# A change to a kernel

A Trainium2 kernel in raw Bass. Each change is traced through the code before it is run; then its result is given, and at the end why.

## The inputs

The reference program's inputs, by name, type and shape:

~~~text
L0_attn_a_x: float32 [32, 256, 128]
L0_attn_a_mu_x: float32 [128]
L0_attn_a_W_x1: float32 [128, 160]
L0_attn_a_W_x2: float32 [128, 5, 32]
L0_attn_a_x_bias: float32 [5, 128]
L0_attn_a_W_r: float32 [128, 64]
L0_attn_a_W_w1: float32 [128, 64]
L0_attn_a_W_w2: float32 [64, 64]
L0_attn_a_b_w2: float32 [64]
L0_attn_a_W_k: float32 [128, 64]
L0_attn_a_W_v: float32 [128, 128]
L0_attn_a_W_g: float32 [128, 128]
L0_attn_a_u: float32 [16, 4]
L0_attn_a_gn_w: float32 [128]
L0_attn_a_gn_b: float32 [128]
L0_attn_a_W_o: float32 [128, 128]
L0_attn_b_wq: float32 [128, 128]
L0_attn_b_bq: float32 [128]
L0_attn_b_wk: float32 [128, 128]
L0_attn_b_bk: float32 [128]
L0_attn_b_wv: float32 [128, 128]
L0_attn_b_bv: float32 [128]
L0_attn_b_wg: float32 [128, 128]
L0_attn_b_bg: float32 [128]
L0_attn_b_wo: float32 [128, 128]
L0_attn_b_bo: float32 [128]
L0_attn_b_wd: float32 [16, 128]
L0_attn_b_bd: float32 [16]
L0_attn_b_gamma: float32 [128]
L0_attn_b_beta: float32 [128]
L0_ffn_router_w: float32 [8, 128]
L0_ffn_w1: float32 [8, 128, 512]
L0_ffn_b1: float32 [8, 512]
L0_ffn_w2: float32 [8, 512, 128]
L0_ffn_b2: float32 [8, 128]
L1_attn_a_A: float32 [128, 128]
L1_attn_a_B_w: float32 [128, 128]
L1_attn_a_C_w: float32 [128, 128]
L1_attn_a_D: float32 [128]
L1_attn_b_Wr: float32 [1024, 128]
L1_attn_b_br: float32 [1024]
L1_attn_b_Wk: float32 [1024, 128]
L1_attn_b_bk: float32 [1024]
L1_attn_b_Wv: float32 [1024, 128]
L1_attn_b_bv: float32 [1024]
L1_attn_b_Wo: float32 [128, 1024]
L1_attn_b_bo: float32 [128]
L1_attn_b_time_decay: float32 [1024]
L1_attn_b_U: float32 [1024]
L1_ffn_w1: float32 [128, 512]
L1_ffn_b1: float32 [512]
L1_ffn_w2: float32 [512, 128]
L1_ffn_b2: float32 [128]
~~~

## The kernel

This version passes the check below. Parts that the changes do not touch are left out, as marked.

~~~python
import concourse.bass as bass
from concourse import mybir
from contextlib import ExitStack
import numpy as np
F32 = mybir.dt.float32
F16 = mybir.dt.float16
BF16 = mybir.dt.bfloat16
U32 = mybir.dt.uint32
ALU = mybir.AluOpType
ACT = mybir.ActivationFunctionType
AX = mybir.AxisListType
P = 128
D = 128
T = 256
B = 32
# ... lines 16 to 69 left out
def at_least(eng, sem, v):
    if not (isinstance(v, int) and v <= 0):
        eng.wait_ge(sem, v)
def sems(nc, ctx, stage, names):
    named = {n: ctx.enter_context(nc.semaphore(stage + n)) for n in names.split()}
# ... lines 75 to 119 left out
def stage_ffn(nc, k, tag, w1, b1, w2, b2rep, out=None, arrive=None, loads=()):
    HID = w1.shape[1]
    NJ = HID // P
    with ExitStack() as ctx:
        s = sems(nc, ctx, tag, "ln_tick ln_rstd turned xT_ready up_done gelu_done down_done bias_done res_done stored")
        ps = lambda name, shape: ctx.enter_context(nc.psum_tensor(tag + name, shape, F32))
# ... lines 126 to 146 left out
        def _(dve):
# ... lines 148 to 152 left out
            def residual(g, slot):
                dve.wait_ge(s["down_done"], g + 1)
# ... lines 155 to 177 left out
        def _(pe):
# ... lines 179 to 192 left out
            def down(g, slot, wait):
# ... lines 194 to 201 left out
                m.then_inc(s["down_done"], 1)
# ... lines 203 to 209 left out
        def _(act):
# ... lines 211 to 215 left out
            def gelu(g, slot, wait):
                for j in range(NJ):
                    act.wait_ge(s["up_done"], g * NJ + j + 1)
                    if wait and j == 0:
                        act.wait_ge(s["down_done"], g)
# ... lines 221 to 231 left out
def stage_rwkv(nc, k, tag, w, x_in, arrive, loads):
    with ExitStack() as ctx:
        s = sems(nc, ctx, tag, "pre zero ln_tick ln_rstd shift_done xn_done turned xT_ready delta_done xm_done low_done low_out "
                 "mus_done dm_done xi_done tw_done tw_out w_done ew_done dec_done k_done k_out r_done r_out vv_done vv_out "
                 "gate_done th_done gg_done v_done kv_done scan_done rs_done ruk_done c_done cv_done oc_done sq_done "
                 "norm log_done y0_done n_done nT_done nt_out z_done y_done res_done")
        ps = lambda name, shape: ctx.enter_context(nc.psum_tensor(tag + name, shape, F32))
        sb = lambda name, shape, dt=F32: ctx.enter_context(nc.sbuf_tensor(tag + name, shape, dt))
        vp = ps("vp", [P, 2, GW])
        bank = ps("bank", [P, 5, GW])
# ... lines 242 to 254 left out
        S = sb("S", [P, VQ, 2, T + 1])
# ... lines 256 to 282 left out
        BANK = {"m0": 0, "m1": 1, "m2": 2, "m3": 3, "m4": 0, "w": 0, "vv": 1, "gate": 2, "c": 3, "low0": 3,
                "turn": 4, "nT": 4, "y": 4, "low1": 0}
        at = {name: bank[:, b, :] for name, b in BANK.items()}
# ... lines 286 to 294 left out
        def _(dve):
# ... lines 296 to 300 left out
            def moments(p):
                base, u = p * MOMENTS, p % 2
                if p == 4:
                    dve.wait_ge(x_in, 48)
                at_least(dve, s["ln_tick"], base)
                at_least(dve, s["shift_done"], p - 1)
                for i in range(GT):
                    nc.vector.bn_stats(k.stats[:, i, :], k.X[:, p * GT + i, :]).then_inc(s["ln_tick"], 1)
                dve.wait_ge(s["ln_tick"], base + GT)
                mean_e, dev_e, mean_o, dev_o = (k.stats[:, :, j] for j in (1, 2, 4, 5))
                nc.vector.tensor_tensor(k.diff[:], mean_e, mean_o, ALU.subtract).then_inc(s["ln_tick"], 1)
                nc.vector.scalar_tensor_tensor(out=k.dev[:], in0=dev_e, scalar=D * LN_EPS, in1=dev_o, op0=ALU.add, op1=ALU.add)\
                    .then_inc(s["ln_tick"], 1)
                nc.vector.tensor_tensor(mean[:, u, :], mean_e, mean_o, ALU.add).then_inc(s["ln_tick"], 1)
                dve.wait_ge(s["ln_tick"], base + GT + 1)
                nc.vector.scalar_tensor_tensor(out=k.diff[:], in0=k.diff[:], scalar=D / 4, in1=k.diff[:], op0=ALU.mult, op1=ALU.mult)\
                    .then_inc(s["ln_tick"], 1)
                dve.wait_ge(s["ln_tick"], base + GT + 4)
                nc.vector.tensor_tensor(k.dev[:], k.dev[:], k.diff[:], ALU.add).then_inc(s["ln_tick"], 1)
                nc.vector.tensor_scalar(mean[:, u, :], mean[:, u, :], -0.5, None, ALU.mult).then_inc(s["ln_tick"], 1)
                dve.wait_ge(s["ln_tick"], base + GT + 5)
                nc.vector.tensor_scalar(vareps[:, u, :], k.dev[:], 1.0 / D, None, ALU.mult).then_inc(s["ln_tick"], 1)
# ... lines 323 to 356 left out
            def gate(p):
                dve.wait_ge(s["th_done"], p + 1)
                at_least(dve, s["z_done"], p - 2)
                nc.vector.scalar_tensor_tensor(out=gg[:, p % 3, :], in0=th[:], scalar=1.0, in1=at["gate"],
                                               op0=ALU.add, op1=ALU.mult).then_inc(s["gg_done"], 1)
# ... lines 362 to 381 left out
            def gated(p):
                dve.wait_ge(s["nt_out"], p + 1)
                dve.wait_ge(s["gg_done"], p + 1)
                at_least(dve, s["y_done"], p)
                nc.vector.tensor_tensor(z[:], nt[:], gg[:, p % 3, :], ALU.mult).then_inc(s["z_done"], 1)
            def residual(p):
                dve.wait_ge(s["y_done"], p + 1)
                xg = k.X[:, p * GT:(p + 1) * GT, :].rearrange("p a b -> p (a b)")
                nc.vector.tensor_tensor(xg, at["y"], xg, ALU.add).then_inc(s["res_done"], 1)
            for g in range(-3, NG + 2):
# ... lines 392 to 419 left out
                if has(g + 3):
                    moments(g + 3)
                if has(g + 1):
                    gate(g + 1)
# ... lines 424 to 427 left out
        def _(pool):
            nc.gpsimd.memset(S[:, :, :, 0:1], 0.0)
            nc.gpsimd.memset(xT[:, :, :, 0:1], 0.0).then_inc(s["zero"], 1)
            def inverse(p):
                u = p % 2
                pool.wait_ge(s["ln_tick"], (p + 1) * MOMENTS)
                at_least(pool, s["xn_done"], p - 1)
                nc.gpsimd.tensor_tensor(rstd[:, u, :], vareps[:, u, :], k.neg_half[:], ALU.pow).then_inc(s["ln_rstd"], 1)
                pool.wait_ge(s["ln_rstd"], p + 1)
                nc.gpsimd.tensor_tensor(shift[:, u, :], mean[:, u, :], rstd[:, u, :], ALU.mult).then_inc(s["shift_done"], 1)
# ... lines 438 to 451 left out
            for g in range(-3, NG + 1):
# ... lines 453 to 466 left out
                if has(g + 3):
                    inverse(g + 3)
        @block.tensor
        def _(pe):
# ... lines 471 to 523 left out
            def gate(p):
                pe.wait_ge(s["xi_done"], 3 * p + 3)
                nc.tensor.matmul(at["gate"], lhsT=w["a_wg"][:], rhs=xi[:, 4, :], start=True, stop=True).then_inc(s["gate_done"], 1)
# ... lines 527 to 540 left out
            def out(p):
# ... lines 542 to 546 left out
                mm.then_inc(s["y_done"], 1)
# ... lines 548 to 566 left out
            for g in range(-3, NG + 2):
# ... lines 568 to 579 left out
                if has(g + 1):
# ... lines 581 to 584 left out
                    gate(g + 1)
# ... lines 586 to 594 left out
        def _(act):
            act.wait_ge(s["pre"], 3)
            act.wait_ge(s["zero"], 1)
            def root(p):
                nc.scalar.preload_act_table_set("natural_log_exp_and_others")
                act.wait_ge(s["norm"], NORM * p + 1)
                nc.scalar.activation(lnv[:], ss[:], ACT.Ln, scale=1.0 / VD, bias=epsc[:, 0:1]).then_inc(s["log_done"], 1)
                act.wait_ge(s["log_done"], p + 1)
                at_least(act, s["n_done"], p)
                nc.scalar.activation(y0[:], lnv[:], ACT.Exp, scale=-0.5).then_inc(s["y0_done"], 1)
# ... lines 605 to 617 left out
            def affine(p):
                act.wait_ge(s["nT_done"], p + 1)
                at_least(act, s["z_done"], p)
                nc.scalar.activation(nt[:], at["nT"], ACT.Identity, scale=gw[:, 0:1], bias=gw[:, 1:2]).then_inc(s["nt_out"], 1)
# ... lines 622 to 625 left out
            def decay(p):
# ... lines 627 to 630 left out
                nc.scalar.activation(dec[:, p % 2, :], ew[:], ACT.Exp, scale=-1.0).then_inc(s["dec_done"], 1)
            def gate(p):
                act.wait_ge(s["gate_done"], p + 1)
                at_least(act, s["gg_done"], p)
                nc.scalar.activation(th[:], at["gate"], ACT.Tanh, scale=0.5).then_inc(s["th_done"], 1)
# ... lines 636 to 640 left out
            def layernorm(p):
                u = p % 2
                act.wait_ge(s["shift_done"], p + 1)
                at_least(act, s["turned"], p - 1)
                for i in range(GT):
                    mm = nc.scalar.activation(k.xn[:, u, i, :], k.X[:, p * GT + i, :], ACT.Identity, scale=rstd[:, u, i:i + 1],
# ... lines 647 to 656 left out
            for g in range(-3, NG + 1):
# ... lines 658 to 664 left out
                if has(g - 1):
                    root(g - 1)
                if has(g + 1):
                    key(g + 1)
                    decay(g + 1)
                    gate(g + 1)
# ... lines 671 to 696 left out
def retention_project(nc, k, tag, w, scr, VO, XM):
    with ExitStack() as ctx:
# ... lines 699 to 701 left out
        ps = lambda name, shape: ctx.enter_context(nc.psum_tensor(tag + name, shape, F32))
# ... lines 703 to 715 left out
        gate = sb("gate", [P, 2, GW])
# ... lines 717 to 720 left out
        def _(dve):
# ... lines 722 to 731 left out
            def work(g, slot, i):
# ... lines 733 to 737 left out
                nc.vector.scalar_tensor_tensor(out=gate[:, slot, :], in0=th[:], scalar=1.0, in1=gateb[:], op0=ALU.add,
# ... lines 739 to 753 left out
        def _(act):
# ... lines 755 to 759 left out
            def normalise(g, slot):
                at_least(act, s["turned"], g - 1)
                for i in range(GT):
                    n = g * GT + i
                    mm = nc.scalar.activation(k.xn[:, slot, i, :], k.X[:, n, :], ACT.Identity, scale=k.rstd_all[:, n:n + 1],
                                              bias=k.shift_all[:, n:n + 1])
                mm.then_inc(s["xn_done"], 1)
            def gates(g):
                act.wait_ge(s["g_done"], g + 1)
                at_least(act, s["gate_done"], g)
                nc.scalar.activation(th[:], gp[:], ACT.Tanh, scale=0.5, bias=hbg[:, 0:1])
                nc.scalar.activation(gateb[:], gp[:], ACT.Identity, bias=w["c_bg"][:, 0:1]).then_inc(s["th_done"], 1)
            def split(g, slot, i):
# ... lines 773 to 781 left out
            for g in range(NG):
# ... lines 783 to 787 left out
                split(g, g % 2, g // 2)
# ... lines 789 to 815 left out
        def _(sp):
            def store(g, slot):
# ... lines 818 to 820 left out
                nc.sync.dma_start(scr["gate"][:, at], gate[:, slot, :]).then_inc(out_sem[slot], 16)
# ... lines 822 to 830 left out
def retention_decay(nc, k, tag, w, scr, XM, LD, Qm):
    with ExitStack() as ctx:
        s = sems(nc, ctx, tag, "pre mm th e ld ldd back parts r_out biased")
        BL = B * HB // P
        ps = ctx.enter_context(nc.psum_tensor(tag + "ps", [HB, B], F32))
# ... lines 836 to 841 left out
        part = sb("part", [P, 4, BL, P], F16)
# ... lines 843 to 851 left out
        def _(act):
            act.wait_ge(s["pre"], 2)
            act.wait_ge(s["mm"], 1)
            nc.scalar.activation(t[:], ps[:], ACT.Tanh, scale=0.5 / T, bias=hb[:, 0:1]).then_inc(s["th"], 1)
            act.wait_ge(s["th"], 1)
            nc.scalar.activation(t[:], t[:], ACT.Exp, scale=-4 * LN2, bias=ec[:, 0:1]).then_inc(s["e"], 1)
            act.wait_ge(s["e"], 1)
            nc.scalar.preload_act_table_set("natural_log_exp_and_others")
            nc.scalar.activation(t[:], t[:], ACT.Ln, scale=-1.0, bias=1.0).then_inc(s["ld"], 1)
        @block.sync
        def _(sp):
# ... lines 863 to 869 left out
            for r in range(4):
                sp.wait_ge(s["parts"], 6)
                nc.sync.dma_start(scr["aug"][r].rearrange("(l b) h q -> (b h) l q", l=BL), part[:, r]).then_inc(s["r_out"], 16)
            sp.wait_ge(s["r_out"], 64)
        @block.vector
        def _(dve):
# ... lines 876 to 884 left out
            for r in range(2):
                dve.wait_ge(s["parts"], r + 1)
                nc.vector.tensor_copy(part[:, 2 * r], full[:, r]).then_inc(s["parts"], 1)
            for r in range(2):
                dve.wait_ge(s["parts"], r + 3)
                nc.vector.tensor_tensor(part[:, 2 * r + 1], full[:, r], part[:, 2 * r], ALU.subtract).then_inc(s["parts"], 1)
def retention_attend(nc, k, tag, w, scr, VO, LD, Qm, mv):
    with ExitStack() as ctx:
# ... lines 893 to 897 left out
        ps = lambda name, shape: ctx.enter_context(nc.psum_tensor(tag + name, shape, F32))
# ... lines 899 to 903 left out
        misc = ps("misc", [P, 4, P])
# ... lines 905 to 947 left out
        def _(pe):
# ... lines 949 to 958 left out
            def turn_max(i, u):
# ... lines 960 to 963 left out
                nc.tensor.transpose(misc[0:2 * HB, 0, :], M[:, u % 2, :], k.ident[:]).then_inc(s["mt_done"], 1)
# ... lines 965 to 992 left out
            def turn_back(b, more):
# ... lines 994 to 996 left out
                for qt in range(2):
                    pe.wait_ge(s["on_done"], 2 * b + qt + 1)
                    m = nc.tensor.transpose(misc[:, 1 + qt, :], O[:, qt].rearrange("p h d -> p (h d)"), k.ident[:])
# ... lines 1000 to 1032 left out
        def _(dve):
# ... lines 1034 to 1043 left out
            def negate(i, u):
# ... lines 1045 to 1050 left out
                nc.vector.tensor_scalar(MT[:, u % 2, :], misc[0:2 * HB, 0, :], -1.0, None, ALU.mult).then_inc(s["neg_done"], 1)
# ... lines 1052 to 1089 left out
        def _(act):
            def decay(b, u, h):
                if h == 0:
                    at_least(act, s["dmul_done"], HB * (b - 1))
                nc.scalar.activation(Dm[:, u % 2, h, :], w["c_pos"][:], ACT.Exp, scale=LD[:, bass.ds(b * HB + h, 1)]).then_inc(s["dexp"], 1)
# ... lines 1095 to 1099 left out
            def place(b):
                act.wait_ge(s["o_done"], b + 1)
                act.wait_ge(s["vs_done"], b + 1)
                nc.scalar.copy(VO[:, bass.ds(b * 2, 2), :], misc[:, 1:3, :]).then_inc(s["vo_done"], 1)
# ... lines 1104 to 1153 left out
def retention_finish(nc, k, tag, w, scr, VO, mv):
    with ExitStack() as ctx:
        NS = 4
        s = sems(nc, ctx, tag, "mm dm sqd var ve rst ab gin0 gin1 gin2 gin3 za_done z_done y_done res_done nh")
        gin = [s[f"gin{u}"] for u in range(NS)]
        ps = lambda name, shape: ctx.enter_context(nc.psum_tensor(tag + name, shape, F32))
# ... lines 1160 to 1170 left out
        gate = sb("gate", [P, NS, GW])
# ... lines 1172 to 1175 left out
        def _(sp):
            for g in range(NG):
                at_least(sp, s["z_done"], g - NS + 1)
                nc.sync.dma_start(gate[:, g % NS, :], scr["gate"][:, g * GW:(g + 1) * GW]).then_inc(gin[g % NS], 16)
        @block.tensor
        def _(pe):
# ... lines 1182 to 1184 left out
            for g in range(NG):
# ... lines 1186 to 1190 left out
                m.then_inc(s["y_done"], 1)
        @block.vector
        def _(dve):
# ... lines 1194 to 1208 left out
            def apply(g):
                dve.wait_ge(s["za_done"], g + 1)
                dve.wait_ge(gin[g % NS], 16 * (g // NS + 1))
                at_least(dve, s["y_done"], g - 1)
                nc.vector.tensor_tensor(z[:, g % 2, :], za[:, g % 2, :], gate[:, g % NS, :], ALU.mult).then_inc(s["z_done"], 1)
            def residual(g):
                dve.wait_ge(s["y_done"], g + 1)
# ... lines 1216 to 1230 left out
        def _(act):
            act.wait_ge(s["ab"], 4)
            for g in range(NG):
                at_least(act, s["z_done"], g - 1)
                for b in range(2):
                    at = 2 * g + b
                    mm = nc.scalar.activation(za[:, g % 2, b * T:(b + 1) * T], VO[:, 2 * at:2 * at + 2, :].rearrange("p a q -> p (a q)"),
                                              ACT.Identity, scale=a[:, at:at + 1], bias=sh[:, at:at + 1])
                mm.then_inc(s["za_done"], 1)
def retention_scratch(nc):
    d = lambda name, shape, dt=F32: nc.dram_tensor(name, shape, dt).ap()
    return {"q": d("q_d", [HG, 3 * HD, HG, TOK], F16), "k": d("k_d", [HG, 3 * HD, HG, TOK], F16), "gate": d("gate_d", [P, TOK]),
            "ld": d("ld_d", [B, HB]), "aug": d("aug_d", [4, B, HB, P], F16)}
def stage_wkv(nc, k, tag, w):
# ... lines 1245 to 1253 left out
    with ExitStack() as ctx:
        s = sems(nc, ctx, tag, "ln_tick ln_rstd turned xT_ready mixed k_done kw_done r_done v_done cb_done ca_done tr_done y_done "
# ... lines 1256 to 1258 left out
        ps = lambda name, shape: ctx.enter_context(nc.psum_tensor(tag + name, shape, F32))
# ... lines 1260 to 1267 left out
        part = sb("part", [P, 3, 2, T])
# ... lines 1269 to 1307 left out
        def _(dve):
# ... lines 1309 to 1336 left out
            def mixes(g, slot, i, wait):
# ... lines 1338 to 1344 left out
                nc.vector.scalar_tensor_tensor(out=mix[:, slot, i, :, :, 1:P], in0=two(xT[:, :, 1:T - 1]), scalar=EPS[n],
                                               in1=two(part[:, i, :, 1:T - 1]), op0=ALU.mult, op1=ALU.add).then_inc(s["mixed"], 1)
                nc.vector.scalar_tensor_tensor(out=mix[:, slot, i, :, :, 0], in0=xT[:, :, 0:T:T - 1],
                                               scalar=EPS[n], in1=part[:, i, :, 0:T:T - 1],
# ... lines 1349 to 1387 left out
            def residual(g):
                dve.wait_ge(s["y_done"], (g + 1) * UN)
# ... lines 1390 to 1429 left out
        def _(pool):
            nc.gpsimd.memset(xT[:, :, 0:1], 0.0)
            nc.gpsimd.memset(low[:], math.log(DOWN))
            nc.gpsimd.memset(part[:, :, :, T - 1:T], 1.0).then_inc(s["pre_p"], 1)
# ... lines 1434 to 1465 left out
        def _(pe):
# ... lines 1467 to 1485 left out
            def gate(n, m, slot):
                at_least(pe, s["ev_done"], n)
                project(rv[:], 0, "b_wr", m, slot).then_inc(s["r_done"], 1)
# ... lines 1489 to 1516 left out
            def out(n, m, free):
# ... lines 1518 to 1524 left out
                mm.then_inc(s["y_done"], 1)
            def slot(g, n, m, u, begun=UN, ended=0):
                was = lambda lag: u if m >= lag else 1 - u
                of = lambda lag: (g if m >= lag else g - 1, n - lag, (m - lag) % UN)
                if begun >= 1 and ended < 2:
                    gate(*of(1)[1:], was(1))
# ... lines 1531 to 1565 left out
        def _(act):
            act.wait_ge(s["pre_p"], 1)
            def evac(g, wait):
# ... lines 1569 to 1572 left out
                for i, n in enumerate("rkv"):
                    mm = nc.scalar.activation(part[:, i, :, 0:T - 1], seq(gt[:])[:, :, 1:T], ACT.Copy, scale=1.0 - EPS[n], bias=1.0)
# ... lines 1575 to 1582 left out
            def gate(n, m):
                act.wait_ge(s["r_done"], n + 1)
                at_least(act, s["d_done"], n - 3)
                nc.scalar.activation(er[:, m % 4, :], rv[:], ACT.Exp, scale=-1.0).then_inc(s["er_done"], 1)
# ... lines 1587 to 1594 left out
            def recip(n, m):
                act.wait_ge(s["d_done"], n + 1)
                nc.scalar.activation(lnd[:, m % 2, :], dt_[:, m % 2, :], ACT.Ln, scale=DOWN).then_inc(s["log_done"], 1)
                act.wait_ge(s["log_done"], n + 1)
                at_least(act, s["rec_done"], n - 1)
                nc.scalar.activation(y0[:, m % 2, :], lnd[:, m % 2, :], ACT.Exp, scale=-1.0, bias=low[:, 0:1]).then_inc(s["y0_done"], 1)
            def back(n, m):
                act.wait_ge(s["tr_done"], n + 1)
                at_least(act, s["y_done"], n - 1)
# ... lines 1604 to 1609 left out
            def slot(g, n, m, begun=UN, ended=0):
                if begun >= 4 and ended < 5 and place(m + UN - 4)[2] == 0:
                    carry_attention(n - 4, (m - 4) % UN)
                if begun >= 1 and ended < 2:
                    gate(n - 1, (m - 1) % UN)
# ... lines 1615 to 1642 left out
QB = 4
NQ = B // QB
SL = NE * CAP
NCH = 5
CH = SL // NCH
QW = QB * CAP
RB = P // NE
def stage_route(nc, k, tag, w, xn_d, val_d, idx_d):
    with ExitStack() as ctx:
        s = sems(nc, ctx, tag, "ln_tick ln_rstd xn_done turned xT_ready logits stored0 stored1 soft exp_done rows work top0 top1 out")
        ps = lambda name, shape: ctx.enter_context(nc.psum_tensor(tag + name, shape, F32))
# ... lines 1654 to 1690 left out
        def _(dve):
            def moments(g, u):
                at_least(dve, s["ln_tick"], g * MOMENTS)
                at_least(dve, s["xn_done"], (g - 1) * GT)
                for i in range(GT):
                    nc.vector.bn_stats(k.stats[:, i, :], k.X[:, g * GT + i, :]).then_inc(s["ln_tick"], 1)
                dve.wait_ge(s["ln_tick"], g * MOMENTS + GT)
                mean_e, dev_e, mean_o, dev_o = (k.stats[:, :, j] for j in (1, 2, 4, 5))
                nc.vector.tensor_tensor(k.diff[:], mean_e, mean_o, ALU.subtract).then_inc(s["ln_tick"], 1)
                nc.vector.scalar_tensor_tensor(out=k.dev[:], in0=dev_e, scalar=D * LN_EPS, in1=dev_o, op0=ALU.add, op1=ALU.add)\
                    .then_inc(s["ln_tick"], 1)
                nc.vector.tensor_tensor(mean[:, u, :], mean_e, mean_o, ALU.add).then_inc(s["ln_tick"], 1)
                dve.wait_ge(s["ln_tick"], g * MOMENTS + GT + 1)
                nc.vector.scalar_tensor_tensor(out=k.diff[:], in0=k.diff[:], scalar=D / 4, in1=k.diff[:], op0=ALU.mult, op1=ALU.mult)\
                    .then_inc(s["ln_tick"], 1)
                dve.wait_ge(s["ln_tick"], g * MOMENTS + GT + 4)
                nc.vector.tensor_tensor(k.dev[:], k.dev[:], k.diff[:], ALU.add).then_inc(s["ln_tick"], 1)
                nc.vector.tensor_scalar(mean[:, u, :], mean[:, u, :], 0.5, None, ALU.mult).then_inc(s["ln_tick"], 1)
                dve.wait_ge(s["ln_tick"], g * MOMENTS + GT + 5)
                nc.vector.tensor_scalar(vareps[:, u, :], k.dev[:], 1.0 / D, None, ALU.mult).then_inc(s["ln_tick"], 1)
# ... lines 1711 to 1718 left out
            moments(0, 0)
            for u in range(2):
                moments(u + 1, 1 - u)
                normalise(u, u, False)
            for i in range(1, NG // 2):
                for u in range(2):
                    g = i * 2 + u
                    if g + 1 < NG:
                        moments(g + 1, 1 - u)
# ... lines 1728 to 1773 left out
                for i in range(GT):
                    mm = nc.tensor.transpose(turn[:, slot, i * P:(i + 1) * P], k.xn[:, slot, i, :], k.ident[:])
                mm.then_inc(s["turned"], 1)
            def logits(g, slot):
                pe.wait_ge(s["xT_ready"], g + 1)
                for i in range(GT):
                    mm = nc.tensor.matmul(lg[:, g * GT + i, :], lhsT=xT[:, slot, i * P:(i + 1) * P], rhs=w["m_router"][:],
                                          start=True, stop=True)
                mm.then_inc(s["logits"], 1)
            turn_in(0, 0, False)
            turn_in(1, 1, False)
            for i in range(0, NG // 2 - 1):
                for u in range(2):
                    g = i * 2 + u
                    logits(g, u)
                    turn_in(g + 2, u, True)
            logits(NG - 2, 0)
            logits(NG - 1, 1)
            pe.wait_ge(s["soft"], 5)
            for r in range(2):
                for h in range(2):
                    mm = nc.tensor.transpose(rows[:, r, h * P:(h + 1) * P],
                                             sc[:, h, r * RB:(r + 1) * RB, :].rearrange("p b e -> p (b e)"), k.ident[:])
            mm.then_inc(s["rows"], 1)
        @block.scalar
        def _(act):
            def evac(g, slot, wait):
                act.wait_ge(s["turned"], g + 1)
                if wait:
                    act.wait_ge(s["logits"], g - 1)
                nc.scalar.copy(xT[:, slot, :], turn[:, slot, :]).then_inc(s["xT_ready"], 1)
            evac(0, 0, False)
            evac(1, 1, False)
            for i in range(1, NG // 2):
                for u in range(2):
                    evac(i * 2 + u, u, True)
            act.wait_ge(s["soft"], 2)
            nc.scalar.activation(ex[:], dl[:], ACT.Exp).then_inc(s["exp_done"], 1)
# ... lines 1812 to 1818 stand in the diff
        hid = ps("hid", [P, 2, 512])
        yp = ps("yp", [P, 2, 512])
        tok = sb("tok", [P, 2])
        steps = sb("steps", [P, T])
        both = sb("both", [B, 2, SL])
        cols = sb("cols", [CH, 2, NCH, B])
        xs = sb("xs", [P, 2, 2 * QB, D])
        xh = sb("xh", [P, 2, 2 * QB, D], F16)
        xl = sb("xl", [P, 2, 2 * QB, D], F16)
        ir = sb("ir", [P, 2, QB, SL])
        oh = sb("oh", [P, 2, 2, SL], F16)
        xg = sb("xg", [P, 2, NE, QB, CAP])
        hT = sb("hT", [P, 2, NJH, QW])
        yT = sb("yT", [P, 2, QB, NE, CAP])
        YS = 3
        ys = sb("ys", [CH, YS, 3, NCH, D], BF16)
        rest = sb("rest", [CH, YS, NCH, D])
        sel = sb("sel", [CH, QB, NCH, T], BF16)
        W2 = 2 * QB
        st = sb("st", [P, W2, 6])
        diff = sb("diff", [P, W2])
        dev = sb("dev", [P, W2])
        vareps = sb("vareps", [P, W2])
        neg_half = sb("neg_half", [P, W2])
        AHEAD = W2 + 7
        stage = (s["stage0"], s["stage1"])
# ... lines 1845 to 1852 stand in the diff
        for unit in range(8):
            take_place(("g", 0, unit))
        for q in range(NQ + 1):
            for e in range(NE):
                for unit in GATHERS[e] if q + 1 < NQ else ():
                    take_place(("g", q + 1, unit))
                if q > 0 and e in TURNS:
                    take_place(("t", q - 1, TURNS[e], 0))
                    take_place(("t", q - 1, TURNS[e], 1))
                if q > 0 and e in OUTS:
                    take_place(("o", q - 1, OUTS[e]))
        bank = lambda *unit: ring[unit] % 4
        @block.sync
        def _(sp):
            def load(q, slot):
                if q >= 2:
                    sp.wait_ge(s["misc"], ring["g", q - 2, 7] + 1)
                nc.sync.dma_start(xs[:, slot, :, :], xn_d[bass.ds(q * 2 * QB, 2 * QB), :, :].rearrange("a p d -> p a d"))\
                    .then_inc(stage[slot], 16)
                nc.sync.dma_start(ir[:, slot, :, :].rearrange("p b s -> p (b s)"),
                                  idx_d[bass.ds(q * QB * NE, QB * NE), :].rearrange("r c -> (r c)").partition_broadcast(P))\
                    .then_inc(stage[slot], 16)
            for q in range(4):
                load(q, q % 2)
                if q == 1:
                    for i, d in enumerate((val_d, idx_d)):
                        nc.sync.dma_start(both[:, i, :], d.rearrange("(b e) c -> b (e c)", e=NE)).then_inc(s["slots"], 16)
            for i in range(2, NQ // 2):
                for u in range(2):
                    load(i * 2 + u, u)
            begin_loads(nc, arrive, loads)
            sp.wait_ge(s["slots"], 32)
            for u in range(2):
                sp.wait_ge(stage[u], 32 * (NQ // 2))
            sp.wait_ge(arrive, 16 * len(loads))
        @block.gpsimd
        def _(pool):
            nc.gpsimd.iota(tok[:], pattern=[[P, 2]], base=0, channel_multiplier=1,
                           allow_small_or_imprecise_dtypes=True).then_inc(s["const"], 1)
            nc.gpsimd.iota(steps[:], pattern=[[1, T]], base=0, channel_multiplier=0,
                           allow_small_or_imprecise_dtypes=True).then_inc(s["const"], 1)
            nc.gpsimd.memset(neg_half[:], -0.5).then_inc(s["root"], 1)
            pool.wait_ge(s["root"], 1)
            def inverse(q):
                at = slice(q * W2, (q + 1) * W2)
                pool.wait_ge(s["ahead"], AHEAD * (q + 1))
                nc.gpsimd.tensor_tensor(k.rstd_all[:, at], vareps[:], neg_half[:], ALU.pow).then_inc(s["root_done"], 1)
                pool.wait_ge(s["root_done"], q + 1)
                nc.gpsimd.tensor_tensor(k.shift_all[:, at], k.mean_neg[:, at], k.rstd_all[:, at], ALU.mult).then_inc(s["shift_done"], 1)
            def low_part(q, slot):
                pool.wait_ge(s["high"], q + 1)
                nc.gpsimd.tensor_tensor(xl[:, slot], xs[:, slot], xh[:, slot], ALU.subtract).then_inc(s["low"], 1)
            def rest_parts(q, b):
                n = q * QB + b
                pool.wait_ge(s["misc_free"], ring["t", q, b, 1] + 1)
                nc.gpsimd.tensor_copy(ys[:, n % YS, 1], rest[:, n % YS]).then_inc(s["mid_part"], 1)
                pool.wait_ge(s["mid_part"], n + 1)
                nc.gpsimd.tensor_tensor(ys[:, n % YS, 2], rest[:, n % YS], ys[:, n % YS, 1], ALU.subtract).then_inc(s["last_part"], 1)
            low_part(0, 0)
            low_part(1, 1)
# ... lines 1913 to 1920 stand in the diff
                    low_part(q + 2, q % 2)
# ... lines 1922 to 1928 stand in the diff
            dve.wait_ge(s["const"], 2)
            def onehot(q, slot, b):
                if b == 0:
                    dve.wait_ge(stage[slot], 16 * (q - slot) + 32)
                for h in range(2):
                    nc.vector.tensor_scalar(oh[:, b % 2, h, :], ir[:, slot, b, :], tok[:, h:h + 1], None,
                                            ALU.is_equal).then_inc(s["onehot"], 1)
            def take(q, unit):
                b, er = unit // 2, unit % 2
                dve.wait_ge(s["misc"], ring["g", q, unit] + 1)
                n = NE // 2
                nc.vector.tensor_copy(xg[:, q % 2, er * n:(er + 1) * n, b, :],
                                      misc[:, bank("g", q, unit), 0:n * CAP]
                                      .rearrange("p (e c) -> p e c", e=n)).then_inc(s["misc_free"], 1)
            def y_out(q, e):
                dve.wait_ge(s["down_done"], q * NE + e + 1)
                if e == 0 and q >= 2:
                    dve.wait_ge(s["misc"], ring["t", q - 2, QB - 1, 1] + 1)
                nc.vector.tensor_scalar(yT[:, q % 2, :, e, :], yp[:, e % 2, 0:QW].rearrange("p (b c) -> p b c", b=QB),
                                        w["m_b2"][:, e:e + 1], None, ALU.add).then_inc(s["y_done"], 1)
            def select(q, b):
                if q > 0:
                    dve.wait_ge(s["misc"], ring["o", q - 1, b] + 1)
                for c in range(NCH):
                    nc.vector.tensor_scalar(sel[:, b, c, :], steps[0:CH, :], cols[:, 1, c, bass.ds(q * QB + b, 1)], None, ALU.is_equal)\
                        .then_inc(s["sel_done"], 1)
            def turned(q, b, part):
                n = q * QB + b
                c0, c1 = split[part]
                dve.wait_ge(s["misc"], ring["t", q, b, part] + 1)
                if part == 0 and n >= YS:
                    dve.wait_ge(s["misc"], ring["o", (n - YS) // QB, (n - YS) % QB] + 1)
                    dve.wait_ge(s["last_part"], n - YS + 1)
# ... lines 1962 to 1970 stand in the diff
            def out(q, b):
# ... lines 1972 to 1987 stand in the diff
                nc.vector.scalar_tensor_tensor(out=dev[:], in0=dev_e, scalar=D * LN_EPS, in1=dev_o, op0=ALU.add, op1=ALU.add)\
                    .then_inc(s["ahead"], 1)
                nc.vector.tensor_tensor(k.mean_neg[:, at], mean_e, mean_o, ALU.add).then_inc(s["ahead"], 1)
                dve.wait_ge(s["ahead"], base + 1)
                nc.vector.scalar_tensor_tensor(out=diff[:], in0=diff[:], scalar=D / 4, in1=diff[:], op0=ALU.mult, op1=ALU.mult)\
                    .then_inc(s["ahead"], 1)
                dve.wait_ge(s["ahead"], base + 4)
                nc.vector.tensor_tensor(dev[:], dev[:], diff[:], ALU.add).then_inc(s["ahead"], 1)
                nc.vector.tensor_scalar(k.mean_neg[:, at], k.mean_neg[:, at], -0.5, None, ALU.mult).then_inc(s["ahead"], 1)
                dve.wait_ge(s["ahead"], base + 5)
                nc.vector.tensor_scalar(vareps[:], dev[:], 1.0 / D, None, ALU.mult).then_inc(s["ahead"], 1)
            def quad(q):
                u = q % 2
# ... lines 2001 to 2023 stand in the diff
                    onehot(0, 0, unit // 2 + 1)
                take(0, unit)
            dve.wait_ge(s["cols_ps"], 1)
            nc.vector.tensor_copy(cols[:].rearrange("p i c b -> p (i c b)"), yp[0:CH, 0, 0:2 * NCH * B]).then_inc(s["cols"], 1)
# ... lines 2028 to 2035 stand in the diff
                at_least(pe, s["misc_free"], ring[unit] - 3)
            def gather(q, unit):
                b, er = unit // 2, unit % 2
                slot = q % 2
                n = NE // 2 * CAP
                if unit == 0:
                    pe.wait_ge(s["low"], q + 1)
                pe.wait_ge(s["onehot"], 2 * (QB * q + b + 1))
                free("g", q, unit)
                for h in range(2):
                    for i, part in enumerate((xh, xl)):
                        mm = nc.tensor.matmul(misc[:, bank("g", q, unit), 0:n], lhsT=part[:, slot, 2 * b + h, :],
                                              rhs=oh[:, b % 2, h, er * n:(er + 1) * n], start=(h + i == 0), stop=(h + i == 2))
                mm.then_inc(s["misc"], 1)
            def turn(q, b, part):
                if b == 0 and part == 0:
                    pe.wait_ge(s["y_done"], (q + 1) * NE)
                free("t", q, b, part)
                c0, c1 = split[part]
                for c in range(c0, c1):
                    mm = nc.tensor.transpose(misc[0:CH, bank("t", q, b, part), (c - c0) * D:(c - c0 + 1) * D],
                                             yT[:, q % 2, b, :, :].rearrange("p e c -> p (e c)")[:, c * CH:(c + 1) * CH], k.ident[:])
                mm.then_inc(s["misc"], 1)
            def scatter(q, b):
# ... lines 2060 to 2066 stand in the diff
                        for c in range(NCH):
                            mm = nc.tensor.matmul(misc[:, bank("o", q, b), h * D:(h + 1) * D], lhsT=sel[:, b, c, h * P:(h + 1) * P],
                                                  rhs=ys[:, n % YS, part, c, :], start=(part == 0 and c == 0),
                                                  stop=(part == 2 and c == NCH - 1))
                mm.then_inc(s["misc"], 1)
            def up(q, slot, e, j, later):
                c = e * NJH + j
                if e == 0 and j == 0:
                    pe.wait_ge(s["misc_free"], ring["g", q, 7] + 1)
                if later or c >= 2:
                    pe.wait_ge(s["gelu_done"], q * NE * NJH + c - 1)
                nc.tensor.matmul(hid[:, c % 2, 0:QW], lhsT=w["m_w1"][:, e, j * P:(j + 1) * P],
                                 rhs=xg[:, slot, e, :, :].rearrange("p b c -> p (b c)"), start=True, stop=True)\
                    .then_inc(s["up_done"], 1)
            def down(q, e, j, later):
                pe.wait_ge(s["gelu_done"], q * NE * NJH + e * NJH + j + 1)
                if j == 0 and (later or e >= 2):
                    pe.wait_ge(s["y_done"], q * NE + e - 1)
                mm = nc.tensor.matmul(yp[:, e % 2, 0:QW], lhsT=w["m_w2"][:, e, j, :], rhs=hT[:, e % 2, j, :],
                                      start=(j == 0), stop=(j == NJH - 1))
                if j == NJH - 1:
                    mm.then_inc(s["down_done"], 1)
            def quad(q):
                u = q % 2
                if q == 0:
                    for j in range(NJH):
                        up(q, u, 0, j, False)
                for e in range(NE):
                    for unit in GATHERS[e] if q + 1 < NQ else ():
                        gather(q + 1, unit)
                    if q > 0 and e in TURNS:
                        turn(q - 1, TURNS[e], 0)
                        turn(q - 1, TURNS[e], 1)
                    if q > 0 and e in OUTS:
                        scatter(q - 1, OUTS[e])
                    for j in range(NJH if q < NQ else 0):
                        if e + 1 < NE:
                            up(q, u, e + 1, j, True)
                        elif q + 1 < NQ:
                            up(q + 1, 1 - u, 0, j, True)
                        down(q, e, j, q > 0)
            for unit in range(8):
                gather(0, unit)
            pe.wait_ge(s["slots"], 32)
            for i in range(2):
                for c in range(NCH):
                    at = (i * NCH + c) * B
                    mm = nc.tensor.transpose(yp[0:CH, 0, at:at + B], both[:, i, c * CH:(c + 1) * CH], k.ident[0:B, 0:B])
            mm.then_inc(s["cols_ps"], 1)
            pe.wait_ge(s["cols"], 1)
            for q in range(NQ + 1):
                quad(q)
        @block.scalar
        def _(act):
            def high_part(q, slot):
                act.wait_ge(stage[slot], 16 * (q - slot) + 32)
                nc.scalar.copy(xh[:, slot], xs[:, slot]).then_inc(s["high"], 1)
            def quad(q, u, first, last):
                for e in range(NE):
                    if e == 3 and not last:
                        high_part(q + 2, u)
                    for j in range(NJH):
                        c = e * NJH + j
                        act.wait_ge(s["up_done"], q * NE * NJH + c + 1)
                        if j == 0 and (not first or e >= 2):
# ... lines 2132 to 2137 stand in the diff
            quad(1, 1, False, False)
            for i in range(1, NQ // 2 - 1):
                for u in range(2):
# ... lines 2141 to 2146 stand in the diff
def stage_rnn_ffn(nc, k, tag, w, w1, b1, w2, b2rep, arrive, loads):
    CK = GW // B
    NC = T // CK
    HALF = NG // 2
    HID = w1.shape[1]
    NJ = HID // P
    UN = 2 * NJ
    HW = GW // 2
    with ExitStack() as ctx:
        s = sems(nc, ctx, tag, "xn_done zero turned xT_ready seeded p_done h_done kept scaled direct y_done res_done "
                 "ln_tick ln_rstd fturned fx_ready up_done gelu_done down_done bias_done fres_done")
        ps = lambda name, shape: ctx.enter_context(nc.psum_tensor(tag + name, shape, F32))
        sb = lambda name, shape: ctx.enter_context(nc.sbuf_tensor(tag + name, shape, F32))
        turn = ps("turn", [P, 2, 2, GT, P])
        rec = ps("rec", [P, 2, GW])
        fy = ps("fy", [P, 2, GW])
        hid = turn[:, 0].rearrange("p a b c -> p a (b c)")
        fturn = turn[:, 1, 0]
        y = turn[:, 1, 1]
        xT = sb("xT", [P, B, T])
        H = sb("H", [P, B, T])
        ring = sb("ring", [P, 2, CK, B])
        xd = sb("xd", [P, 2, GT, D])
        fxT = sb("fxT", [P, 2, GW])
        hT = sb("hT", [P, 2, NJ, GW])
        SEEDS = 4
        SC = CK // SEEDS
        C0 = HALF
        OUT_AT = (5, 6, 7, 8)
        TURN_AT = 10
        END = C0 + NG + 3
        block = ctx.enter_context(nc.Block())
        place = lambda n: (n % HALF * GT, n // HALF)
        group = lambda n: k.X[:, 2 * place(n)[0] + place(n)[1]:2 * (place(n)[0] + GT - 1) + place(n)[1] + 1:2, :]
        @block.sync
        def _(sp):
            begin_loads(nc, arrive, loads)
            sp.wait_ge(arrive, 16 * len(loads))
        @block.vector
        def _(dve):
# ... lines 2187 to 2194 left out
            def residual(n):
                dve.wait_ge(s["y_done"], n + 1)
# ... lines 2197 to 2206 left out
            def ffn_residual(n):
                dve.wait_ge(s["down_done"], n + 1)
# ... lines 2209 to 2225 left out
        def _(pool):
# ... lines 2227 to 2234 left out
            def keep(c):
                pool.wait_ge(s["h_done"], (c + 1) * CK)
                nc.gpsimd.tensor_copy(H[:, :, c * CK:(c + 1) * CK].rearrange("p b t -> p t b"), ring[:, c % 2]).then_inc(s["kept"], 1)
# ... lines 2238 to 2240 left out
            nc.gpsimd.memset(ring[:, 1, CK - 1, :], 0.0).then_inc(s["zero"], 1)
# ... lines 2242 to 2252 left out
        def _(pe):
# ... lines 2254 to 2268 left out
            def step(c, t):
# ... lines 2270 to 2274 left out
                prev = ring[:, c % 2, t - 1, :] if t else ring[:, 1 - c % 2, CK - 1, :]
                nc.tensor.matmul(rec[:, c % 2, t * B:(t + 1) * B], lhsT=w["r_a"][:], rhs=prev, start=False, stop=True,
                                 skip_group_check=True).then_inc(s["p_done"], 1)
            def out(n, i):
# ... lines 2279 to 2286 left out
                if i == GT - 1:
                    m.then_inc(s["y_done"], 1)
# ... lines 2289 to 2301 left out
            def down(n, u):
# ... lines 2303 to 2309 left out
                if u == UN - 1:
                    m.then_inc(s["down_done"], 1)
# ... lines 2312 to 2334 left out
        def _(act):
# ... lines 2336 to 2340 left out
            def step(c, t):
# ... lines 2342 to 2345 left out
                nc.scalar.activation(ring[:, c % 2, t, :], rec[:, c % 2, t * B:(t + 1) * B], ACT.Tanh).then_inc(s["h_done"], 1)
# ... lines 2347 to 2351 left out
            def gelu(n, u):
                j, half = u // 2, u % 2
                if u == 0:
                    at_least(act, s["down_done"], n - 1)
# ... lines 2356 to 2510 left out
~~~

## The check

Each version is built for the chip and then run in the instruction-level simulator with its race detector on. The run must end, and the outputs must be finite and agree with the reference within bounds. A version can fail by a data race, a semaphore race, a deadlock, NaN or inf, wrong values, a read of memory that it has not written, or a refusal by the build. The simulator fills memory that was never written with NaN and refuses most reads of bytes that still belong to an earlier tile. The race detector takes semaphore waits and drains, with what follows from them, as order. Queue order serves between TensorE's matmuls and transposes, except in the row-tile case below; on another engine it does not order a compute instruction's write after an earlier compute instruction's read, whatever the distance. It also counts as data races, when nothing orders them, two engines on one PSUM bank and 32-partition quadrant, reads included; two matmuls from different row tiles of one tiling mode into one bank and quadrant; and two Pool instructions in which different Q7 cores both read or both write the same 16 partitions, the cores being counted from each operand's start partition. A wait on an engine's compute instruction covers its earlier compute instructions. Most reads of SBUF or PSUM bytes last written under another tensor's name are refused, padding included.

## Change 1, to the kernel above

~~~diff
--- before.py
+++ after.py
@@ -1812,7 +1812,7 @@
 def stage_experts(nc, k, tag, w, xn_d, val_d, idx_d, arrive, loads):
     with ExitStack() as ctx:
         s = sems(nc, ctx, tag, "const slots cols_ps cols high low stage0 stage1 onehot misc misc_free up_done gelu_done "
-                 "down_done y_done sel_done first_part mid_part last_part ahead root root_done shift_done")
+                 "down_done y_done sel_done first_part last_first mid_part last_part ahead root root_done shift_done")
         ps = lambda name, shape: ctx.enter_context(nc.psum_tensor(tag + name, shape, F32))
         sb = lambda name, shape, dt=F32: ctx.enter_context(nc.sbuf_tensor(tag + name, shape, dt))
         misc = ps("misc", [P, 4, 512])
@@ -1845,8 +1845,9 @@
         block = ctx.enter_context(nc.Block())
         split = ((0, 3), (3, 5))
         GATHERS = {0: (0,), 1: (1,), 2: (2,), 3: (3,), 4: (4,), 5: (5, 6), 6: (7,), 7: ()}
-        TURNS = {0: 0, 1: 1, 3: 2, 4: 3}
+        TURNS = {0: 0, 1: 1, 2: 2, 4: 3}
         OUTS = {2: 0, 4: 1, 5: 2, 6: 3}
+        BEHIND = {3: 0, 5: 1, 6: 2, 7: 3}
         ring = {}
         def take_place(unit):
             ring[unit] = len(ring)
@@ -1913,8 +1914,6 @@
             for q in range(NQ + 1):
                 if q > 0:
                     rest_parts(q - 1, 0)
-                if q > 1:
-                    inverse(q - 2)
                 if q > 0:
                     rest_parts(q - 1, 1)
                 if q + 2 < NQ:
@@ -1922,7 +1921,7 @@
                 if q > 0:
                     rest_parts(q - 1, 2)
                     rest_parts(q - 1, 3)
-            inverse(NQ - 1)
+                    inverse(q - 1)
             pool.wait_ge(s["shift_done"], NQ)
         @block.vector
         def _(dve):
@@ -1962,9 +1961,13 @@
                 y = lambda c: misc[0:CH, bank("t", q, b, part), (c - c0) * D:(c - c0 + 1) * D]
                 gate = lambda c: cols[:, 0, c, n:n + 1]
                 for c in range(c0, c1):
-                    nc.vector.tensor_scalar(ys[:, n % YS, 0, c, :], y(c), gate(c), None, ALU.mult).then_inc(s["first_part"], 1)
+                    if q < NQ - 1:
+                        nc.vector.tensor_scalar(ys[:, n % YS, 0, c, :], y(c), gate(c), None, ALU.mult).then_inc(s["first_part"], 1)
                 for c in range(c0, c1):
-                    dve.wait_ge(s["first_part"], n * NCH + c + 1)
+                    if q < NQ - 1:
+                        dve.wait_ge(s["first_part"], n * NCH + c + 1)
+                    else:
+                        dve.wait_ge(s["last_first"], b * NCH + c1)
                     m = nc.vector.scalar_tensor_tensor(out=rest[:, n % YS, c, :], in0=y(c), scalar=gate(c), in1=ys[:, n % YS, 0, c, :],
                                                        op0=ALU.mult, op1=ALU.subtract)
                 m.then_inc(s["misc_free"], 1)
@@ -1972,16 +1975,16 @@
                 dve.wait_ge(s["misc"], ring["o", q, b] + 1)
                 xb = k.X[:, bass.ds((q * QB + b) * 2, 2), :].rearrange("p a d -> p (a d)")
                 nc.vector.tensor_tensor(xb, misc[:, bank("o", q, b), 0:2 * D], xb, ALU.add).then_inc(s["misc_free"], 1)
-            def bn(q, i0, i1):
-                at_least(dve, s["root_done"], q)
-                if i0 == 0:
-                    dve.wait_ge(s["misc_free"], ring["o", q, QB - 1] + 1)
+            def bn(q, b):
+                dve.wait_ge(s["misc_free"], ring["o", q, b] + 1)
+                if b == 0:
                     at_least(dve, s["ahead"], AHEAD * q)
-                for i in range(i0, i1):
+                for i in (2 * b, 2 * b + 1):
                     nc.vector.bn_stats(st[:, i, :], k.X[:, q * W2 + i, :]).then_inc(s["ahead"], 1)
             def moments(q):
                 base = AHEAD * q + W2
                 at = slice(q * W2, (q + 1) * W2)
+                at_least(dve, s["root_done"], q)
                 dve.wait_ge(s["ahead"], base)
                 mean_e, dev_e, mean_o, dev_o = (st[:, :, j] for j in (1, 2, 4, 5))
                 nc.vector.tensor_tensor(diff[:], mean_e, mean_o, ALU.subtract).then_inc(s["ahead"], 1)
@@ -2001,23 +2004,23 @@
                 if q + 1 < NQ:
                     onehot(q + 1, 1 - u, 0)
                 for e in range(NE):
-                    if q > 1 and e in (0, 1):
-                        bn(q - 2, e * QB, (e + 1) * QB)
-                    if q > 1 and e == 2:
-                        moments(q - 2)
                     if q + 1 < NQ and e % 2 == 0 and e // 2 + 1 < QB:
                         onehot(q + 1, 1 - u, e // 2 + 1)
                     for unit in GATHERS[e] if q + 1 < NQ else ():
                         take(q + 1, unit)
-                    if q > 0 and e < QB:
-                        select(q - 1, e)
                     if q > 0 and e in TURNS:
                         turned(q - 1, TURNS[e], 0)
                         turned(q - 1, TURNS[e], 1)
                     if q > 0 and e in OUTS:
                         out(q - 1, OUTS[e])
+                    if e in BEHIND and q < NQ:
+                        select(q, BEHIND[e])
+                    if e in BEHIND and q > 0:
+                        bn(q - 1, BEHIND[e])
                     if q < NQ:
                         y_out(q, e)
+                if q > 0:
+                    moments(q - 1)
             onehot(0, 0, 0)
             for unit in range(8):
                 if unit % 2 == 0 and unit // 2 + 1 < QB:
@@ -2028,8 +2031,6 @@
             dve.wait_ge(s["cols"], 1)
             for q in range(NQ + 1):
                 quad(q)
-            bn(NQ - 1, 0, W2)
-            moments(NQ - 1)
         @block.tensor
         def _(pe):
             def free(*unit):
@@ -2060,7 +2061,10 @@
                 n = q * QB + b
                 free("o", q, b)
                 pe.wait_ge(s["sel_done"], (n + 1) * NCH)
-                pe.wait_ge(s["first_part"], (n + 1) * NCH)
+                if q < NQ - 1:
+                    pe.wait_ge(s["first_part"], (n + 1) * NCH)
+                else:
+                    pe.wait_ge(s["last_first"], (b + 1) * NCH)
                 pe.wait_ge(s["last_part"], n + 1)
                 for h in range(2):
                     for part in range(3):
@@ -2132,6 +2136,16 @@
                             act.wait_ge(s["down_done"], q * NE + e - 1)
                         nc.scalar.activation(hT[:, e % 2, j, :], hid[:, c % 2, 0:QW], ACT.Gelu,
                                              bias=w["m_b1"][:, c:c + 1]).then_inc(s["gelu_done"], 1)
+            def first_parts(q, b, part):
+                n = q * QB + b
+                c0, c1 = split[part]
+                act.wait_ge(s["misc"], ring["t", q, b, part] + 1)
+                if part == 0:
+                    act.wait_ge(s["misc"], ring["o", (n - YS) // QB, (n - YS) % QB] + 1)
+                    act.wait_ge(s["last_part"], n - YS + 1)
+                for c in range(c0, c1):
+                    nc.scalar.activation(ys[:, n % YS, 0, c, :], misc[0:CH, bank("t", q, b, part), (c - c0) * D:(c - c0 + 1) * D],
+                                         ACT.Identity, scale=cols[:, 0, c, n:n + 1]).then_inc(s["last_first"], 1)
             high_part(0, 0)
             high_part(1, 1)
             quad(0, 0, True, False)
@@ -2141,6 +2155,9 @@
                     quad(i * 2 + u, u, False, False)
             quad(NQ - 2, 0, False, True)
             quad(NQ - 1, 1, False, True)
+            for b in range(QB):
+                for part in range(2):
+                    first_parts(NQ - 1, b, part)
 def stage_moe(nc, k, tag, w, xn_d, val_d, idx_d, arrive, loads):
     stage_route(nc, k, tag + "r_", w, xn_d, val_d, idx_d)
     stage_experts(nc, k, tag + "x_", w, xn_d, val_d, idx_d, arrive, loads)
~~~

### Trace

1. Hunks in order.
 - The name list gains semaphore `last_first`.
 - `TURNS` moves b=2 from e=3 to e=2, and `BEHIND = {3: 0, 5: 1, 6: 2, 7: 3}` is new. `ring` is rebuilt from `TURNS`.
 - Pool: `inverse(q - 1)` closes each trip. The old `inverse(q - 2)` and the tail call go.
 - DVE `turned`: for q = NQ-1 the `ys[...,0]` writes go, and the wait is on `last_first`.
 - DVE `bn(q, b)`: two slices a call, waiting on `misc_free`. `root_done` moves to `moments`.
 - DVE `quad`: `select(q, BEHIND[e])` and `bn(q - 1, BEHIND[e])` follow `out`, `moments(q - 1)` ends the quad, and the tail calls go.
 - PE `scatter`: waits on `last_first` in the last quad.
 - ACT: `first_parts` reads `misc` and writes `ys[:, n % YS, 0, c, :]` after `quad(NQ - 1...)`.

2. Constants: B=32, QB=4, NQ=8, W2=8, AHEAD=15, NCH=5, YS=3. Each group makes 8 `bn_stats` increments plus 7 in `moments`, which is 15.

3. Does the new `TURNS` break the ring of four banks? The ring table, PE `quad` and DVE `quad` all visit gather, turn, out within each e. At e=2 with q=1..6 that is g2, t(2,0), t(2,1), o0. `free` waits `misc_free >= ring - 3`, meaning the unit four places back was evacuated. DVE increments once per unit in the same order. For o0 at place r the unit r-4 precedes g2, so nothing waits on itself. The numbering agrees.

4. Do three open `ys` slots suffice? For q'=q-1, n=4q'..4q'+2 take three different slots before scatter b=0. b=2 has n-3 = 4(q'-1)+3, scattered at e=6 of the previous quad. b=3 at e=4 needs o(q',0), issued at e=2. Both waits can be met, and they cover the overwrites of `ys` and `rest`.

5. Can Pool stall this? In trip q it does rest 0, rest 1, `low_part(q + 2)`, rest 2, rest 3, then `inverse(q - 1)`. `low_part(q+2)` needs ACT `high_part(q+2)` at the start of e=3, which needs earlier gelus only. The e=2 scatter needs rest 0, the e=4 scatter rest 1, and the e=5 scatter rest 2. None of them blocks the e=2 ups that ACT needs. `inverse(q-1)` waits `ahead >= 15q`, which DVE reaches at the end of quad q. PE in quad q+1 gathers q+2 and needs `low >= q+3`, already reached in trip q. No cycle here; the final trip q=8 runs `inverse(7)`, so `shift_done` reaches 8.

6. `select` now runs a quad early. Might it overwrite `sel[:, b]` while PE still reads it? In quad q it writes at e=3,5,6,7 for b=0..3. Its wait is `misc >= ring["o", q-1, b] + 1`, and scatter(q-1,b) is issued at e=2,4,5,6, so the read is finished and the wait can be met. In quad 0 there is no earlier reader. `cols` is waited by `dve.wait_ge(s["cols"], 1)` and `steps` by `const`. `sel_done` still rises in n order, 5 each: scatter(0,0) asks 5, scatter(7,3) asks 160. All 32 calls happen for q=0..7.

7. `bn(q-1, b)` reads `k.X` slices 8(q-1)+2b and +1. `out(q-1,b)` wrote exactly slices ((q-1)*4+b)*2 and the next, incrementing `misc_free`, which `bn` waits for at `ring + 1`. That out precedes bn on DVE, so the wait is reachable. `st` is rewritten only after `ahead >= 15(q-1)`, the end of the previous moments, taken at b=0 and inherited by b=1..3. First trip q=1: count 0. Last q=8: 105.

8. Was `root_done` needed by `bn`? Pool never reads `st`; it reads `vareps`. `moments(q)` takes `root_done >= q` before any of its writes, so `vareps` for group q-1 has been read. For q=7 that is `inverse(6)`, at the end of Pool trip 7, before DVE finishes quad 8. `mean_neg` columns differ by group. `diff` and `dev` are covered by the earlier `ahead` wait. Closed by `at_least(dve, s["root_done"], q)`.

9. `first_parts` against DVE on PSUM: the Trainium skill's PSUM page says two engines reading one bank and quadrant together collide. For b=0, ACT makes 3 increments in part 0, then 2 in part 1. DVE waits `last_first >= b*5 + c1`, so 3 then 5; for b=3, 18 then 20. Each value is the end of ACT's reads of that bank. ACT then reads the next ring place, another bank. PE reuses a bank after `misc_free`, incremented by DVE after that wait, so ACT's reads are covered too. Outs use other places of the same four-deep window.

10. `ys` part 0 written by ACT: n=28 reuses slot 1 of n=25. `misc >= o(6,1)+1` covers PE's reads. `last_part >= 26` implies Pool's wait on `misc_free` for t(6,1,1), hence DVE's write and its read in the subtract. For n=31 the predecessor is 28: o(7,0) is issued at e=2, while t(7,3) comes at e=4. PE turns for b=0..2 are issued without needing ACT's `first_parts` beyond bank freeing; t(7,3) also stands behind scatter(7,0) in PE's queue. No cycle appears: scatter(7,0) needs `last_first >= 5`, reached from b=0.

11. Readers of the new bytes: DVE's subtract waits as in step 9. PE scatter(7,b) waits (b+1)*5, so 5..20; ACT emits 20 in all. `first_part` stops at 140, and the last user, scatter(6,3), asks 28*5=140. The unprinted `n >= YS` guard in `first_parts` is unneeded because n >= 28.

12. Operand legality: ACT reads fp32 PSUM, writes bf16 SBUF, and takes a `[CH,1]` fp32 scale; it may access both memories. Is `cols` ordered for ACT? PE waited `cols` before the quads and ACT waits on later `misc` increments, so it follows. Identity with scale and zero bias computes gate*y, the same product; the skill's ScalarE page lists identity in every set. The residual is computed from the stored bf16 part, so a rounding difference is absorbed.

13. All increments of `last_first` come from ACT in queue order, so its waits have one source. The drop of tail `bn`/`moments` is matched by quad 8.

14. Nothing traced stays open. The riskiest new access is ACT's read of the turned bank beside DVE's read of it, closed by `dve.wait_ge(s["last_first"], b * NCH + c1)`. The forecast is a pass, with the residual risk in unprinted code.

Verdict before the run: it passes the check (chance of passing: 91 in 100).

### Result

The version passed the check. It also gave the right result on a Trainium2 chip.

## Why change 1 passed

A near version failed with a data race:

~~~text
PsumBankConflict: PSUM bank conflict (core 0): DVE READ(m0_x_misc) and the earlier Activation READ(m0_x_misc) both use PSUM bank 0, partitions 0-31, and nothing orders them: the earlier instruction is Activation instruction #582 and engine DVE is only synchronized with Activation instructions through #580.
Prior Instruction I-10044 : ACT Activation out=[dt.bfloat16@m0_x_ys_set+2176:[[5760, 104], [1, 128]]] in=[dt.float32@m0_x_misc_set+256:[[2048, 104], [1, 128]], 0, dt.float32@m0_x_cols_set+92:[[320, 104], [1, 1]], 0] func=ActivationFunctionType.Identity  update:S[m0_x_last_first]++1
[cut]
~~~

From that version to this one:

~~~diff
--- before.py
+++ after.py
@@ -1968,5 +1968,5 @@
                         dve.wait_ge(s["first_part"], n * NCH + c + 1)
                     else:
-                        dve.wait_ge(s["last_first"], b * NCH + c + 1)
+                        dve.wait_ge(s["last_first"], b * NCH + c1)
                     m = nc.vector.scalar_tensor_tensor(out=rest[:, n % YS, c, :], in0=y(c), scalar=gate(c), in1=ys[:, n % YS, 0, c, :],
                                                        op0=ALU.mult, op1=ALU.subtract)
~~~

The easiest place to break is `turned` in the last quad, where Activation and DVE both read one turned PSUM bank. `first_parts` reads one slice per `c` and adds 1 to `last_first` each time. DVE then reads the same bank for `rest`. It waits for `b * NCH + c1`: 3 then 5 for b=0, and 18 then 20 for b=3. Each value is Activation's last read of that bank.

The near version waited for `b * NCH + c + 1`, which orders each slice with its own producer but not the bank. The message shows it: Activation #582 has input offset 256, slice c=2, and `cols` offset 92 = 2·32+28, so n=28, b=0, part 0. DVE was synchronized only through #580, two activations earlier, which fits the wait for 1 at c=0. Its read of bank 0 could meet Activation's reads of c=1 and c=2.

The rule comes from the message and from the Trainium skill's PSUM page: two engines on one bank and quadrant conflict, reads against reads included, even at disjoint columns. Afterwards Activation moves to a different bank. PE refills a bank only after DVE's `misc_free`, which follows the `c1` wait. This version passed the check and gave the right result on a chip.

The trace in hindsight. The forecast was right. Step 9 decided it: the values 3, 5, 18 and 20 recount correctly, and it tests the bank rather than the slice. The near version's message confirms that reading.

One phrase in step 9 is false: "ACT then reads the next ring place". After t(7,2,1) the next place is o(7,0), since `OUTS` has e=2 for b=0 and `TURNS` has e=4 for b=3; Activation's next read is two places on. In a ring of four that is still another bank. Two smaller phrases are also wrong, without effect on the verdict. Step 5 says `high_part(q + 2)` needs earlier gelus only, but it also waits on `stage[slot]`, whose load waits for g(q,7), issued in the quad before. Step 11 speaks of an unprinted `n >= YS` guard in `first_parts`, but that function is printed whole and has no such guard.

Steps 3 to 8 and 10 recount correctly, among them 105 and 160. The pass settles the doubts on the moved `select`, `bn` and `inverse` for the check.

To carry over. When a change gives a second engine reads of a PSUM bank, check that each wait covers the other engine's last access to that bank and quadrant, not only the slice about to be used.
